# A change to a kernel

A Trainium2 kernel in raw Bass. Each change is traced through the code before it is run; then its result is given, and at the end why.

## The inputs

From the reference program:

~~~python
kernel_name = 'mk_gnn_ffn_d1_gnn_r8_0d09bc'
_drawn_inputs = setup_inputs
def setup_inputs(seed: int=0):
    np.random.seed(seed)
    _w = jnp.asarray
    def _rec_inputs():
        import jax
        import jax.numpy as jnp
        _gk = jax.random.key(seed)
        x = -0.000125 + 0.9999 * jax.random.normal(jax.random.fold_in(_gk, 1), (8192, 512), jnp.float32)
        src = jax.random.randint(jax.random.fold_in(_gk, 2), (131072,), 0, 8192, jnp.int32)
        dst = jax.random.randint(jax.random.fold_in(_gk, 3), (131072,), 0, 8192, jnp.int32)
        _o = jnp.argsort(dst, stable=True)
        src = src[_o]
        dst = dst[_o]
        edge_weight = jax.random.uniform(jax.random.fold_in(_gk, 12), (131072,), jnp.float32, 0.0, 0.999998)
        return (x, src, dst, edge_weight)
    x, src, dst, edge_weight = _rec_inputs()
    def _L0_gnn_setup():
        import jax, jax.numpy as jnp
        import numpy as np
        N_NODES = 8192
        N_EDGES = 65536
        FEAT_DIM = 512
        EMBED_DIM = 512
        key = jax.random.key(seed)
        k1, k2, k3, k4, k5 = jax.random.split(key, 5)
        x = jax.random.normal(k1, (N_NODES, FEAT_DIM), dtype=jnp.float32)
        limit = float(np.sqrt(6.0 / (EMBED_DIM + FEAT_DIM)))
        weight = jax.random.uniform(k2, (EMBED_DIM, FEAT_DIM), dtype=jnp.float32, minval=-limit, maxval=limit)
        row = jax.random.randint(k3, (N_EDGES,), 0, N_NODES, dtype=jnp.int64)
        col = jax.random.randint(k4, (N_EDGES,), 0, N_NODES, dtype=jnp.int64)
        vals = jax.random.uniform(k5, (N_EDGES,), dtype=jnp.float32)
        return {'x': x, 'weight': weight, 'row': row, 'col': col, 'vals': vals}
    _L0_gnn_all = _L0_gnn_setup()
    _L0_gnn_in = {k: v for k, v in _L0_gnn_all.items() if k in ('weight',)}
    del _L0_gnn_all
    def _L0_ffn_setup():
        import jax, jax.numpy as jnp
        import numpy as np
        MARK_AX = 0
        OP_MUL = 1
        OPCODE_BASE = 2
        ALU_LO, ALU_HI = (64, 80)
        AX_CARRY_LO, AX_CARRY_HI = (96, 112)
        OUTPUT_LO, OUTPUT_HI = (128, 144)
        NIB_A, NIB_B, RESULT, OP_START = (0, 1, 2, 3)
        GE_DIM = 160
        N_POS = 8
        N_LAYERS = 7
        OPCODE = 27
        def _decode_nibble(x16):
            return jnp.argmax(x16 > 0.5, axis=-1).astype(x16.dtype)
        key = jax.random.key(seed)
        k1, k2, k3 = jax.random.split(key, 3)
        x_bd = jax.random.uniform(k1, (4, 1024, 512), dtype=jnp.float32)
        W = jax.random.normal(k2, (N_LAYERS, GE_DIM, GE_DIM), dtype=jnp.float32) * 0.05
        b = jax.random.normal(k3, (N_LAYERS, GE_DIM), dtype=jnp.float32) * 0.01
        return {'x_bd': x_bd, 'W': W, 'b': b}
    _L0_ffn_all = _L0_ffn_setup()
    _L0_ffn_in = {k: v for k, v in _L0_ffn_all.items() if k in ('W', 'b')}
    del _L0_ffn_all
    return {'x': x, 'src': src, 'dst': dst, 'edge_weight': edge_weight, 'L0_gnn_weight': _L0_gnn_in['weight'], 'L0_ffn_W': _L0_ffn_in['W'], 'L0_ffn_b': _L0_ffn_in['b']}
def setup_inputs(seed=0):
    import zlib
    import numpy as np
    out = dict(_drawn_inputs(seed))
    spreads = {}
    factors = {}
    for name, (base, spread) in spreads.items():
        noise = np.random.default_rng([zlib.crc32(name.encode()), seed]).standard_normal(out[name].shape)
        drawn = base * np.exp(spread * noise) if base else spread * noise
        out[name] = jnp.asarray(drawn.astype(out[name].dtype))
    for name, factor in factors.items():
        out[name] = (out[name] * factor).astype(out[name].dtype)
    return out
~~~

## The kernel

This version passes the check below. Parts that the changes do not touch are left out, as marked.

~~~python
from contextlib import ExitStack
from itertools import chain, islice
import concourse.bass as bass
from concourse import mybir
F32 = mybir.dt.float32
I32 = mybir.dt.int32
I16 = mybir.dt.int16
BF16 = mybir.dt.bfloat16
# ... lines 9 to 15 stand in the diff
    T = N // P
    KD = D // P
    PARTS = 4
    NC = E // (P * PARTS)
    NS = NC + T - 1
    NSP = NC + T
    AHEAD = 8
    MORE = 2 * AHEAD
    CH = PARTS * NC
# ... lines 25 to 38 stand in the diff
    LH = L - 2
    QUARTERS = 4
    QT = T // QUARTERS
    GS = 216
    PASSES = -(-QT * P // GS)
# ... lines 44 to 49 stand in the diff
    IN_A, IN_B, IN_OP, RESULT = 0, 1, 3 + 27, 2
    NIB0, OUT0 = 64, 128
    EPS = 1e-5
# ... lines 53 to 76 left out
        for what in ("maxima", "counts", "rows"):
# ... lines 78 to 83 left out
    ON_TENSOR = ("turn", "maxima summed", "counts summed", "rows summed")
    assert sum(what == "turn" for what, _, _ in SORT_SLOTS) == TURNS
    assert sum(what == "weights" for what, _, _ in SORT_SLOTS) % 2 == 1
# ... lines 87 to 93 stand in the diff
        for g in range(2):
            for at, (what, _, _) in enumerate(SORT_SLOTS):
                if g and vector > end - 12.0 and not is_open:
                    head = at
# ... lines 98 to 113 left out
    LAST = (PARTS - 1) * NS
# ... lines 115 to 122 left out
    assert FIRST_HOTS + QT // 2 < FIRST_PACK
    BEHIND_TILE, INVERTS, HEAD = plan()
    HEAD_TURNS = sum(what == "turn" for what, _, _ in SORT_SLOTS[:HEAD])
    def slots_with_steps():
# ... lines 127 to 140 stand in the diff
        def sb(name, shape, dt=F32):
            return ctx.enter_context(nc.sbuf_tensor(name, shape, dt))
# ... lines 143 to 149 stand in the diff
        AT_IOTA = AT_EARLY + EARLY
        AT_DATA = AT_IOTA + N // 2
# ... lines 152 to 158 stand in the diff
                at[0] += n
                assert at[0] <= end, (at[0], end)
# ... lines 161 to 180 stand in the diff
        iota_n = region[:, AT_IOTA:AT_DATA].bitcast(I16)
        carve = carver(AT_DATA, AT_SORT)
        parts = [(carve(NC, I32), carve(NC), carve(NC)) for _ in range(PARTS)]
        dst_i, src_f, weight = ([part[i] for part in parts] for i in range(3))
        carve = carver(AT_SORT, AT_TAB)
# ... lines 186 to 191 left out
        carve = carver(AT_TAB, REGION)
        tile_of = carve(NSP).bitcast(I32)
        chunk_end = carve(NC).bitcast(I32)
        tile_end = carve(T).bitcast(I32)
        carve = carver(0, AT_EARLY)
# ... lines 197 to 204 left out
        carve = carver(AT_SORT, AT_TAB)
        packed = carve(2 * GS)[0:PIECES, :].rearrange("p (s n) -> p s n", s=2)
        def slot_hot(h):
            return two_hots[:, h % 2] if h else first_hot
        carve = carver(AT_DATA, AT_DATA + 3 * (PARTS - 1) * NC)
# ... lines 210 to 230 left out
        ident = sb("ident", [P, P])
        before = sb("before", [P, P])
        ones = sb("ones", [P, P])
        part_i = sb("part_i", [P, 1], I32)
        part_f = sb("part_f", [P, 1])
        odd_i = sb("odd_i", [P, 1], I32)
# ... lines 237 to 242 stand in the diff
        eps = sb("eps", [P, 1])
        x_sum = sb("x_sum", [P, T])
        x_sq = sb("x_sq", [P, T])
# ... lines 246 to 251 left out
        bias = sb("bias", [GP, 2, L - 1])
        fw_out = sb("fw_out", [GP, 2])
        b_out = sb("b_out", [1, 1])
        psum = ctx.enter_context(nc.psum_tensor("psum", [P, 8 * D], F32))
# ... lines 256 to 262 stand in the diff
            return bank(5 + 2 * (h % 2))[0:PIECES, 0:GS]
        spread_bank, out_bank = bank(6)[:, 0:GS], bank(4)[0:1, 0:2 * GS]
# ... lines 265 to 270 left out
        s_edge = [[sem(f"{what}_loaded{g}") for what in ("src", "dst", "weight")] for g in range(PARTS)]
        s_x = [sem(f"x_loaded{i}") for i in range(LOADS)]
        s_const = sem("constants")
        s_v = sem("vector_steps")
        s_sort = [sem(f"sort_steps{g}") for g in range(PARTS)]
        s_turn_k = [sem(f"keys_turned_psum{g}") for g in range(PARTS)]
        s_turn_w = [sem(f"weights_turned_psum{g}") for g in range(PARTS)]
        s_key_in = [sem(f"keys_turned{g}") for g in range(PARTS)]
        s_wgt_in = [sem(f"weights_turned{g}") for g in range(PARTS)]
        s_index = sem("parts_indexed")
        s_fin = [sem(f"staircase_steps{g}") for g in range(PARTS)]
        s_stair = [sem(f"staircase_sums{g}") for g in range(PARTS)]
        s_tab = sem("parts_tabled")
        s_sum, s_wmean, s_wc = sem("row_sums"), sem("w_means"), sem("w_centred")
# ... lines 285 to 295 stand in the diff
        s_agg = sem("tiles_added")
        s_fw, s_win, s_fb = sem("ffn_w_loaded"), sem("ffn_in_loaded"), sem("ffn_b_loaded")
        s_fz = sem("ffn_in_cleared")
# ... lines 299 to 319 left out
        s_out = sem("stored")
# ... lines 321 to 326 left out
        def counters(eng, *names):
            found = [ctx.enter_context(eng.register(name)) for name in names]
            for register in found:
                eng.reg_mov(register, 0)
            return found
# ... lines 332 to 335 left out
        def not_below_zero(eng, loaded, wanted):
            for of, to in zip(loaded, wanted):
                eng.reg_alu(to, of, 0, ALU.max)
        def row_of(g):
            return slice(32 * g, 32 * g + 1)
# ... lines 341 to 355 left out
        def _(sp):
            def load_edges(g):
                for to, given, done_by in zip((src_f[g].bitcast(I32), dst_i[g], weight[g]), (src, dst, edge_weight), s_edge[g]):
                    sp.dma_start(to, given.rearrange("(g p t) -> g p t", g=PARTS, p=P)[g]).then_inc(done_by, 16)
            def load_x(i):
# ... lines 361 to 380 stand in the diff
                    yield
                with nc.allow_non_contiguous_dma(reason="columns of the first layer, and the biases: a few hundred words"):
# ... lines 383 to 388 left out
                    for h in range(2):
                        e = slice(h * GH, (h + 1) * GH)
                        sp.dma_start(bias[0:GH, h, :], ffn_b[0:L - 1, e].rearrange("l e -> e l")).then_inc(s_fb, 16)
# ... lines 392 to 395 left out
                    sp.dma_start(b_out[:, :], ffn_b[L - 1:L, RESULT:RESULT + 1]).then_inc(s_fb, 16)
# ... lines 397 to 422 left out
            with sp.If_ne(go, 0):
                sp.wait_ge(r_added, 1)
                for h in range(QUARTERS):
                    t = slice(h * QT, (h + 1) * QT)
                    sp.dma_start(out_v[:, t, OUT0:late], x1[:, t, OUT0:late]).then_inc(r_out, 16)
                sp.wait_ge(r_out, 16 * QUARTERS)
            sp.wait_ge(s_out, 16 * (2 * QUARTERS + len(HOT_TILES)))
        @block.gpsimd
        def _(pool):
# ... lines 432 to 438 left out
            pool.affine_select(out=ident[:, :], in_=ones[:, :], compare_op=ALU.is_equal, fill=0.0, base=0,
                               pattern=[[1, P]], channel_multiplier=-1).then_inc(s_const, 1)
            pool.affine_select(out=before[:, :], in_=ones[:, :], compare_op=ALU.is_gt, fill=0.0, base=0,
# ... lines 442 to 468 stand in the diff
                pool.wait_ge(s_mark, h + 1)
                for n in range(h * QT, (h + 1) * QT):
                    pool.tensor_scalar(x1[:, n, :], x1[:, n, :], gain[:, n:n + 1], shift[:, n:n + 1],
                                       ALU.mult, ALU.add).then_inc(s_y, 1)
        @block.scalar
        def _(act):
# ... lines 475 to 477 left out
            def row_sum(a, func, bias, into):
                if sums[0] > 1:
                    act.wait_ge(s_sum, sums[0] - 1)
                act.activation(junk[:, sums[0] % 2, :], a, func, bias=bias, accum_out=into).then_inc(s_sum, 1)
# ... lines 482 to 490 left out
            def x_sums(n):
                act.wait_ge(s_x[n // LT], 16)
# ... lines 493 to 500 left out
            def x_deviations(b):
                act.wait_ge(s_sum, sums[0])
                act.activation(x_sd[:, b * LT:(b + 1) * LT], x_sq[:, b * LT:(b + 1) * LT], ACT.Sqrt, bias=eps[:, 0:1],
                               scale=1.0 / D).then_inc(s_sd, 1)
# ... lines 505 to 516 stand in the diff
                    act.wait_ge(s_rstd, n // LT + 1)
                if n >= 4:
                    act.wait_ge(s_hst[n % 4], 16 * (n // 4))
                act.activation(h_out[:, n % 4, :], bank(n % 4), ACT.Copy, scale=x_rstd[:, n:n + 1]).then_inc(s_hev, 1)
            turned_out = [0, 0]
            def turn_out(g):
                turn = turned_out[g]
                turned_out[g] += 1
                buffer = progress(turn)[1]
                act.wait_ge(s_turn_k[g], turn + 1)
                act.activation(keys[buffer], turned_keys, ACT.Copy).then_inc(s_key_in[g], 1)
                act.wait_ge(s_turn_w[g], turn + 1)
                act.activation(weights_of(g)[buffer], turned_weights, ACT.Copy).then_inc(s_wgt_in[g], 1)
            def turns_out(n):
                for tile, g, what in BEHIND_TILE:
                    if tile == n and what == "turn":
                        turn_out(g)
# ... lines 534 to 545 left out
            known = statistics()
            def some_statistics(units):
# ... lines 548 to 576 stand in the diff
            ends = counters(act, *[f"tile_end{k}" for k in range(AHEAD)])
            ended = counters(act, "tile_ended")
# ... lines 579 to 584 stand in the diff
                    act.wait_ge(s_tab, g + 1)
                if n % AHEAD == 0:
# ... lines 587 to 599 stand in the diff
                        act.wait_ge(s_ev, 2 * n)
                    act.activation(neg_mean[:, :], all_sum[:, n:n + 1], ACT.Copy, scale=-1.0 / D).then_inc(s_ev, 1)
# ... lines 602 to 612 left out
            for h in range(QUARTERS):
                for l in range(L - 1):
                    for e in range(2):
                        act.wait_ge(s_fs[e], h * (L - 1) + l + 1)
                        act.activation(act_f[:, l % 2, e, :], bank(2 * (l % 2) + e)[0:GP, 0:2 * GS], ACT.Relu,
                                       bias=bias[:, e, l:l + 1]).then_inc(s_fa[e], 1)
# ... lines 619 to 638 left out
        def _(dve):
            steps = [0]
            def step(ins):
                steps[0] += 1
                ins.then_inc(s_v, 1)
                dve.wait_ge(s_v, steps[0])
# ... lines 645 to 650 left out
            def sort_edges(g):
# ... lines 652 to 660 left out
                for what, k, j in SORT_SLOTS:
                    if what == "pack":
# ... lines 663 to 667 left out
                        dve.tensor_tensor(keys[0].bitcast(I32), keys[1].bitcast(I32), dst_i[g], ALU.bitwise_or
                                          ).then_inc(s_sort[g], 1)
# ... lines 670 to 675 stand in the diff
                        if k == 1:
                            v = a.rearrange("p (b q) -> p b q", q=4)[:, :, 2:4]
                            dve.tensor_scalar(v, v, -1.0, None, ALU.mult).then_inc(s_sort[g], 1)
                        elif k < 7:
                            u = 1 << (k - 1)
                            v = a.rearrange("p (b q) -> p b q", q=4 * u)[:, :, u:3 * u]
                            dve.tensor_scalar(v, v, -1.0, None, ALU.mult).then_inc(s_sort[g], 1)
# ... lines 683 to 687 left out
                        else:
                            u = 1 << (k - 8)
                            v = a.rearrange("p (b q) -> p b q", q=min(4 * u, NC))[:, :, u:min(3 * u, NC)]
                            dve.tensor_scalar(v, v, -1.0, None, ALU.mult).then_inc(s_sort[g], 1)
                        done += 1
                        dve.wait_ge(s_sort[g], done)
                    elif what == "keys":
# ... lines 695 to 701 left out
                        elif turns:
                            dve.wait_ge(s_wgt_in[g], turns)
# ... lines 704 to 708 left out
                    elif what == "weights":
# ... lines 710 to 716 left out
                        now = 1 - now
                        half = 1 - half
# ... lines 719 to 724 stand in the diff
                            weights_now = turned_weights
                            dve.wait_ge(s_turn_k[g], turns)
                            dve.tensor_copy(keys_now, turned_keys).then_inc(s_key_in[g], 1)
                            dve.wait_ge(s_key_in[g], turns)
# ... lines 729 to 864 left out
            def slot_hots(h):
                for i in range(QT):
                    last = hot_of_tile(h, i, slot_hot(h))
# ... lines 868 to 873 left out
            def beside_last_walk(at):
# ... lines 875 to 884 left out
                for h in range(len(PLACE)):
                    if at == PLACE[h]:
                        place_quarter(h)
# ... lines 888 to 895 stand in the diff
                for _ in range(slots):
                    next(following)
# ... lines 898 to 905 stand in the diff
                settle(dve.tensor_scalar(f_res[:, 0, :], f_res[:, 1, :], 15.0, None, ALU.min))
                dve.scalar_tensor_tensor(answer, f_res[:, 0, GS:2 * GS], 16.0, f_res[:, 0, 0:GS], ALU.mult, ALU.add
# ... lines 908 to 911 left out
            def pick(first, n, unread):
                for i in range(n):
                    last = dve.scalar_tensor_tensor(unread[:, i, :], iota_n[:, 1:GS + 1], slot_of[:, first + i:first + i + 1],
# ... lines 915 to 969 left out
            with dve.If_ne(go, 0):
                dve.wait_ge(s_out, 16 * (2 * QUARTERS + len(HOT_TILES)))
                for h in range(QUARTERS):
                    t = slice(h * QT, (h + 1) * QT)
                    with dve.Fori(1, PASSES) as m:
                        dve.reg_load(go, active[0:1, h, bass.ds(m, 1)])
                        with dve.If_ne(go, 0):
                            dve.reg_add(passes, passes, 1)
                            again(dve.tensor_scalar(slot_of[:, t], slot_of[:, t], -float(GS), None, ALU.add))
                            for i in range(QT):
                                last = hot_of_tile(h, i, two_hots[:, 0])
                            last.then_inc(r_hotf, 1)
# ... lines 982 to 991 left out
        def _(pe):
            pe.wait_ge(s_const, 5)
            def turn_w():
                pe.wait_ge(s_wc, KD)
                for k in range(KD):
# ... lines 997 to 1018 stand in the diff
                pe.wait_ge(s_sort[g], steps - 1)
                if 0 < turn <= BY_SCALAR[g]:
                    pe.wait_ge(s_key_in[g], turn)
                for b in range(NC // P):
                    last = pe.transpose(bank(KEY_BANK)[:, b * P:(b + 1) * P], keys[buffer][:, b * P:(b + 1) * P], ident[:, :])
                last.then_inc(s_turn_k[g], 1)
                pe.wait_ge(s_sort[g], steps)
                if 0 < turn <= BY_SCALAR[g]:
                    pe.wait_ge(s_wgt_in[g], turn)
                for b in range(NC // P):
                    last = pe.transpose(bank(WEIGHT_BANK)[:, b * P:(b + 1) * P],
                                        weights_of(g)[buffer][:, b * P:(b + 1) * P], ident[:, :])
                last.then_inc(s_turn_w[g], 1)
            def turn_maxima(g):
                steps, buffer = progress(TURNS)
                pe.wait_ge(s_sort[g], steps)
                for b in range(NC // P):
                    last = pe.transpose(bank(KEY_BANK)[:, b * P:(b + 1) * P], keys[buffer][:, b * P:(b + 1) * P], ident[:, :])
                last.then_inc(s_stair[g], 1)
            def sum_counts(g):
                pe.wait_ge(s_fin[g], 2)
                blocks = NC // P
# ... lines 1041 to 1043 left out
                for b in range(blocks):
                    last = pe.matmul(counted[0:T, T:T + 1], below[:, b * T:(b + 1) * T], ones[:, 0:1],
                                     start=(b == 0), stop=(b == blocks - 1))
                last.then_inc(s_stair[g], 1)
# ... lines 1048 to 1053 left out
                          start=True, stop=True).then_inc(s_stair[g], 1)
            turned = [0] * PARTS
            def of_sort(g, what):
# ... lines 1057 to 1074 stand in the diff
                        of_sort(g, what)
            def turn_layer(l):
                pe.wait_ge(s_fw, 32)
                if l >= 2:
                    pe.wait_ge(s_fwe, l - 1)
                for d in range(2):
                    for e in range(2):
                        o = d * G + e * GH
                        last = pe.transpose(turned_layer(l)[:, o:o + GH], fw_load[:, e, l, d * GH:(d + 1) * GH],
                                            ident[0:GH, 0:GH])
                last.then_inc(s_fwt, 1)
# ... lines 1086 to 1094 left out
            def sum_pack(h, hots, into):
                for i in range(QT):
                    last = pe.matmul(into, f_in[:, h * QT + i, 0:PIECES], hots[:, i, :], start=(i == 0), stop=(i == QT - 1))
# ... lines 1098 to 1108 left out
            minus_tile, chunk, tile_wanted, chunk_wanted = counters(
                pe, "minus_tile", "chunk", "tile_wanted", "chunk_wanted")
            def add_step(g, i):
# ... lines 1112 to 1118 left out
                pe.reg_alu(chunk_wanted, chunk, 0, ALU.max)
                pe.reg_alu(tile_wanted, tile, 0, ALU.max)
                slot = g * NS + i
# ... lines 1122 to 1130 stand in the diff
            for at, slots in enumerate(slots_with_steps()):
                add_step(*divmod(at, NS))
                for of_part, what in islice(following, slots):
# ... lines 1134 to 1137 left out
                for h in range(len(RANK)):
                    if at == RANK[h]:
                        rank_quarter(h)
# ... lines 1141 to 1156 stand in the diff
                    last = pe.matmul(out_bank, fw_out[:, d:d + 1], act_f[:, (L - 2) % 2, d, :],
                                     start=(d == 0), stop=(d == 1))
                return last
# ... lines 1160 to 1207 left out
            with pe.If_ne(go, 0):
                for h in range(QUARTERS):
                    with pe.Fori(1, PASSES) as m:
                        pe.reg_load(go, active[0:1, h, bass.ds(m, 1)])
                        with pe.If_ne(go, 0):
# ... lines 1213 to 1218 left out
                            for l in range(1, L - 1):
                                pe.reg_add(layers, layers, 1)
                                for d in range(2):
                                    pe.wait_ge(r_fa[d], layers)
                                    for e in range(2):
                                        last = layer(l, d, e)
                                        if d == 1:
                                            last.then_inc(r_fs[e], 1)
# ... lines 1227 to 1233 left out
def kernel(**inputs):
# ... lines 1235 to 1239 left out
    arrays, args = {}, []
    for name in _INS:
# ... lines 1242 to 1247 stand in the diff
    return r.results[0]["out_0"]
~~~

## The check

Each version is built for the chip and then run in the instruction-level simulator with its race detector on. The run must end, and the outputs must be finite and agree with the reference within bounds. A version can fail by a data race, a semaphore race, a deadlock, NaN or inf, wrong values, a read of memory that it has not written, or a refusal by the build. The simulator fills memory that was never written with NaN and refuses most reads of bytes that still belong to an earlier tile. The race detector takes semaphore waits and drains, with what follows from them, as order. Queue order serves between TensorE's matmuls and transposes, except in the row-tile case below; on another engine it does not order a compute instruction's write after an earlier compute instruction's read, whatever the distance. It also counts as data races, when nothing orders them, two engines on one PSUM bank and 32-partition quadrant, reads included; two matmuls from different row tiles of one tiling mode into one bank and quadrant; and two Pool instructions in which different Q7 cores both read or both write the same 16 partitions, the cores being counted from each operand's start partition. A wait on an engine's compute instruction covers its earlier compute instructions. Most reads of SBUF or PSUM bytes last written under another tensor's name are refused, padding included.

## Change 1, to the kernel above

~~~diff
--- before.py
+++ after.py
@@ -9,7 +9,7 @@
 ALU = mybir.AluOpType
 ACT = mybir.ActivationFunctionType
 AX_X = mybir.AxisListType.X
-def gnn_ffn(nc, x, src, dst, edge_weight, gnn_w, ffn_w, ffn_b, out):
+def gnn_ffn(nc, x, src, dst, edge_weight, gnn_w, ffn_w, ffn_b, x_blocks, out):
     P = 128
     N, D = x.shape
     E = src.shape[0]
@@ -25,14 +25,20 @@
     KEY = 13
     QB = (NC * P).bit_length() - 1
     RING = 10
+    KEPT = 32
+    STAGED_PARTS = 2
+    WIDE = T - KEPT + RING
+    SEEDS, OUTS = 3, 3
+    XS = 8
+    FILLED = 44
     SR = 8
     AGG = 4
     TURN_SLOTS = 6
-    FFN_AT = 16
+    FFN_AT = STAGED_PARTS * NC + 64
     LOADS = 16
-    FIRST_LOADS = 6
+    FIRST_LOADS = 4
     LT = T // LOADS
-    LAST_STEPS = 12
+    LAST_STEPS = 40
     L, G = ffn_w.shape[0], ffn_w.shape[1]
     GH = G // 2
     GP = 96
@@ -44,6 +50,7 @@
     HOT_TILES = [(h * QT, QT) for h in range(QUARTERS - 1)] + [(T - QT, QT // 2), (T - QT // 2, QT // 2)]
     PIECES = 7
     RANK_BEHIND = (1, 1)
+    FAR_BEHIND = 2
     SPREAD_BEHIND = 1
     PACK_BEHIND = 3
     MARK_AX, OP_MUL, OPVAL = 0, 1, 2 + 27
@@ -87,7 +94,7 @@
     def plan():
         vector_times = {"pack": 6.0, "flip": 0.3, "keys": 0.65, "weights": 0.65, "turned": 1.9, "maxima": 2.5,
                         "counts": 2.0, "rows": 2.0, "index": 0.4, "source": 0.8}
-        turn, tile, start = 0.9, 3.86, 15.5
+        turn, tile, start = 0.9, 3.43, 15.5
         vector, tensor, n, behind, inverts, b = 3.0, start, 0, [], [], 0
         end = start + T * tile + turn * (TURNS + 3)
         head, is_open = 0, False
@@ -127,14 +134,14 @@
         left = [(g, slot) for g in range(1, PARTS) for slot in SORT_SLOTS[HEAD if g == 1 else 0:]]
         def share(what):
             return {"keys": 1.0, "weights": 0.9, "turned": 0.9, "flip": 0.4, "rest": 0.5}.get(what, 0.7)
-        shares = [share(what) for _, (what, _, _) in left]
-        room = ((PARTS - 1) * NS - LAST_STEPS) / sum(shares)
-        found, at = [0] * (PARTS * NS), 0.0
-        for (g, _), of_one in zip(left, shares):
-            step = int(at * room)
-            assert step < g * NS - LAST_STEPS
-            found[step] += 1
-            at += of_one
+        found = [0] * (PARTS * NS)
+        for part in range(1, PARTS):
+            shares = [share(what) for g, (what, _, _) in left if g == part]
+            first, end = max(0, (part - 1) * NS - LAST_STEPS), part * NS - LAST_STEPS
+            room, at = (end - first) / sum(shares), 0.0
+            for of_one in shares:
+                found[first + int(at * room)] += 1
+                at += of_one
         return found
     ctx = ExitStack()
     with ctx:
@@ -143,7 +150,6 @@
         def sem(name):
             return ctx.enter_context(nc.semaphore(name))
         h_dram = nc.dram_tensor("h_rows", [N, D], F32, kind="Internal").ap()
-        x1 = sb("x1", [P, T, D])
         EARLY = 2 * LH * 2 * GP + 4 * GP + 4 * 2 * GS
         AT_S = RING * D
         AT_EARLY = AT_S + SR * P
@@ -152,7 +158,10 @@
         AT_SORT = AT_DATA + PARTS * 3 * NC
         AT_TAB = AT_SORT + 4 * NC
         REGION = AT_TAB + NSP + NC + T
-        region = sb("region", [P, REGION])
+        rows = sb("rows", [P, T * D + REGION])
+        x1 = rows[:, 0:T * D].rearrange("p (t f) -> p t f", f=D)
+        region = rows[:, T * D:T * D + REGION]
+        summed_dram = nc.dram_tensor("summed_rows", [(T - KEPT) * P, D], F32, kind="Internal").ap()
         def carver(start, end):
             at = [start]
             def carve(n, dt=F32):
@@ -161,20 +170,29 @@
                 v = region[:, at[0] - n:at[0]]
                 return v if dt == F32 else v.bitcast(dt)
             return carve
-        carve = carver(0, AT_IOTA)
-        w_load = carve(KD * D).rearrange("p (k f) -> p k f", k=KD)
+        carve = carver(0, AT_EARLY)
         wT = carve(KD * D).rearrange("p (k f) -> p k f", k=KD)
-        xT = carve(2 * D).rearrange("p (s k n) -> p s k n", s=2, k=KD)
+        all_xT = carve(XS * D)
+        xT = all_xT.rearrange("p (s k n) -> p s k n", s=XS, k=KD)
+        w_load = all_xT[:, (XS - KD) * D:XS * D].rearrange("p (k f) -> p k f", k=KD)
+        carve = carver(AT_EARLY, AT_IOTA)
         h_out = carve(4 * D).rearrange("p (s f) -> p s f", s=4)
         junk = carve(D).bitcast(BF16).rearrange("p (s f) -> p s f", s=2)
-        gathered = region[:, 0:AT_S].rearrange("p (s f) -> p s f", s=RING)
+        far_f = carve(NC)
+        wide_ring = rows[:, KEPT * D:T * D + AT_S].rearrange("p (s f) -> p s f", s=WIDE)
+        ring = region[:, 0:AT_S].rearrange("p (s f) -> p s f", s=RING)
+        def ring_of(g):
+            return (wide_ring, WIDE) if g < STAGED_PARTS else (ring, RING)
         spread = region[:, AT_S:AT_EARLY].rearrange("p (s n) -> p s n", s=SR)
         carve = carver(AT_EARLY, AT_IOTA)
-        all_fwT = carve(2 * LH * 2 * GP)[0:GP, :]
+        fwT_area = carve(2 * LH * 2 * GP)
+        all_fwT = fwT_area[0:GP, :]
+        seed_in = fwT_area[:, 0:SEEDS * D].rearrange("p (s f) -> p s f", s=SEEDS)
         fwT = all_fwT.rearrange("p (h l e) -> p h l e", h=2, l=LH)
         all_fw_in = carve(4 * GP)[0:GP, :]
         fw_in = all_fw_in.rearrange("p (s e) -> p s e", s=2)
         act_area = carve(4 * 2 * GS)
+        summed_out = act_area[:, 0:OUTS * D].rearrange("p (s f) -> p s f", s=OUTS)
         act_f = act_area[0:GP, :].rearrange("p (b h n) -> p b h n", b=2, h=2)
         first_hot = act_area.bitcast(BF16).rearrange("p (t n) -> p t n", t=QT)
         fw_load = act_f.rearrange("p b h n -> p (b h n)")[0:GH, 0:2 * LH * G].rearrange("p (h l d) -> p h l d", h=2, l=LH)
@@ -237,6 +255,9 @@
         odd_sign = sb("odd_sign", [P, 2])
         top_f = sb("top_f", [P, NC // P])
         top_i = sb("top_i", [P, NC // P], I32)
+        far_col = sb("far_col", [P, 1])
+        far_one = sb("far_one", [1, 2])
+        far_i = sb("far_i", [1, 2], I32)
         m_col = sb("m_col", [T, 1])
         last_col = sb("last_col", [T, 1])
         w_sum = sb("w_sum", [P, 2 * KD])
@@ -256,7 +277,7 @@
         banks = psum[:, 0:AGG * D].rearrange("p (t f) -> p t f", t=AGG)
         def bank(i, n=1):
             return psum[:, i * D:(i + n) * D]
-        XT_BANK, LOW_BANK, KEY_BANK, WEIGHT_BANK = 4, 4, 6, 7
+        FAR_BANK, LOW_BANK, KEY_BANK, WEIGHT_BANK = 4, 4, 6, 7
         def ranks(h):
             return bank((7, 7, 6, 4)[h])[:, 0:QT + 1]
         def pack_bank(h):
@@ -285,11 +306,17 @@
         s_wtr, s_wev = sem("w_transposed"), sem("w_evacuated")
         s_mean = sem("x_means_known")
         s_sd, s_rstd = sem("x_deviations"), sem("x_deviations_inverted")
-        s_tr, s_tev, s_mm, s_hev = sem("x_transposed"), sem("xT_ready"), sem("multiplied"), sem("h_evacuated")
+        s_xt = [sem(f"xT_loaded{j}") for j in range(XS // 2)]
+        s_mm, s_hev = sem("multiplied"), sem("h_evacuated")
+        s_far, s_far_turned, s_far_known = sem("far_column"), sem("far_turned"), sem("far_known")
         s_hst = [sem(f"h_stored{u}") for u in range(4)]
         s_gat = [sem(f"rows_gathered{k}") for k in range(RING)]
         s_landed = sem("chunks_landed")
         s_free = sem("slots_free")
+        s_fill = sem("late_rows_filled")
+        s_near = sem("needed_rows_stored")
+        s_seed_in = [sem(f"seed_rows_loaded{k}") for k in range(SEEDS)]
+        s_summed = [sem(f"summed_rows_stored{k}") for k in range(OUTS)]
         s_op = sem("spreads_ready")
         s_done = sem("steps_summed")
         s_seed = sem("banks_seeded")
@@ -361,20 +388,47 @@
                 n = T // LOADS
                 sp.dma_start(x1[:, i * n:(i + 1) * n, :],
                              x[i * n * P:(i + 1) * n * P, :].rearrange("(t p) f -> p t f", p=P)).then_inc(s_x[i], 16)
+            def load_pair(b):
+                if b >= XS // 2:
+                    sp.wait_ge(s_mm, 2 * b - XS + 2)
+                elif 2 * b >= XS - KD:
+                    sp.wait_ge(s_wtr, KD)
+                j = b % (XS // 2)
+                sp.dma_start(xT[:, 2 * j:2 * j + 2, :, :].rearrange("p s k n -> p s (k n)"),
+                             x_blocks[2 * b:2 * b + 2, :, :].rearrange("t p f -> p t f")).then_inc(s_xt[j], 16)
             sp.dma_start(w_load, gnn_w.rearrange("(k p) f -> p k f", p=P)).then_inc(s_w, 16)
             load_edges(0)
             for i in range(FIRST_LOADS):
+                if i < 2:
+                    load_pair(i)
                 load_x(i)
+            for b in range(2, XS // 2):
+                load_pair(b)
+            to_fill = iter(range(FILLED, T, 2))
+            more_x, more_edges = iter(range(FIRST_LOADS, LOADS)), iter(range(1, PARTS))
             for n in range(T):
+                if n >= FILLED:
+                    sp.wait_ge(s_fill, 16 * ((n - FILLED) // 2 + 1))
                 sp.wait_ge(s_hev, n + 1)
                 sp.dma_start(h_dram[n * P:(n + 1) * P, :], h_out[:, n % 4, :]).then_inc(s_hst[n % 4], 16)
-                batch, left = divmod(n, LT)
-                if left == 0 and FIRST_LOADS + batch < LOADS:
-                    load_x(FIRST_LOADS + batch)
-                elif left == 0 and 0 < FIRST_LOADS + batch - LOADS + 1 < PARTS:
-                    load_edges(FIRST_LOADS + batch - LOADS + 1)
+                if n % 2:
+                    if n // 2 + XS // 2 < T // 2:
+                        load_pair(n // 2 + XS // 2)
+                    late = next(to_fill, None) if n >= 2 * (LOADS - FIRST_LOADS) else None
+                    if late is not None:
+                        sp.dma_start(h_dram[late * P:(late + 2) * P, :], x[late * P:(late + 2) * P, :]).then_inc(s_fill, 16)
+                    continue
+                i = next(more_x, None)
+                if i is not None:
+                    load_x(i)
+                    continue
+                g = next(more_edges, None)
+                if g is not None:
+                    load_edges(g)
             def load_ffn():
-                sp.wait_ge(s_fz, 4)
+                sp.wait_ge(s_fz, 3)
+                for k in range(OUTS):
+                    sp.wait_ge(s_summed[k], 16 * len(range(k, STAGED_PARTS * (T - KEPT), OUTS)))
                 for h in range(2):
                     sp.dma_start(fw_load[:, h, :, :], ffn_w[1:L - 1, h * GH:(h + 1) * GH, :].rearrange("l e d -> e l d")
                                  ).then_inc(s_fw, 16)
@@ -442,27 +496,44 @@
                                pattern=[[1, P]], channel_multiplier=-1).then_inc(s_const, 1)
             pool.iota(rev[:, :], [[0, 4], [-1, 16]], base=16, channel_multiplier=0,
                       allow_small_or_imprecise_dtypes=True).then_inc(s_const, 1)
-            for u in range(4):
-                pool.wait_ge(s_hst[u], 16 * (T // 4))
             ends = counters(pool, *[f"chunk_end{k}" for k in range(MORE)])
-            ended = counters(pool, "chunk_ended")
+            ended, far_read, far = counters(pool, "chunk_ended", "rows_read", "rows_wanted")
+            held = [None]
             def slot_free(c):
                 g, i = divmod(c, NC)
-                if i == 0:
+                if held[0] != c // MORE:
                     pool.wait_ge(s_tab, g + 1)
-                if i % MORE == 0:
-                    pool.reg_load(ends, chunk_end[row_of(g), i:i + MORE])
-                not_below_zero(pool, ends[i % MORE:i % MORE + 1], ended)
-                pool.wait_ge(s_done, ended[0])
+                    pool.reg_load(ends, chunk_end[row_of(g), i // MORE * MORE:(i // MORE + 1) * MORE])
+                    held[0] = c // MORE
+                not_below_zero(pool, ends[i % MORE:i % MORE + 1], [ended])
+                pool.wait_ge(s_done, ended)
                 pool.sem_inc(s_free, 1)
+            def near_rows_stored():
+                pool.wait_ge(s_far_known, 1)
+                pool.reg_load(far_read, far_i[0:1, 1:2])
+                pool.reg_alu(far, far_read, 0, ALU.max)
+                for u in range(4):
+                    pool.wait_ge(s_hst[u], far)
+                    pool.sem_inc(s_near, 1)
             for c in range(CH):
                 g, i = divmod(c, NC)
+                into, n_slots = ring_of(g)
+                if c >= n_slots:
+                    slot_free(c - n_slots)
                 if c >= RING:
-                    slot_free(c - RING)
+                    pool.wait_ge(s_gat[c % RING], 16 * (c // RING))
                 if i == 0:
                     pool.wait_ge(s_index, g + 1)
+                if c == 0:
+                    pool.wait_ge(s_sd, LOADS)
+                    near_rows_stored()
+                if c + 1 == T - KEPT:
+                    pool.wait_ge(s_mm, T)
+                if c == NC:
+                    for u in range(4):
+                        pool.wait_ge(s_hst[u], 16 * (T // 4))
                 pool.indirect_dma_start(
-                    gathered[:, (c + 1) % RING, :], None, h_dram,
+                    into[:, (c + 1) % n_slots, :], None, h_dram,
                     bass.IndirectOffsetOnAxis(ap=dst_i[g][:, i:i + 1], axis=0),
                 ).then_inc(s_gat[c % RING], 16)
             for h in range(QUARTERS):
@@ -505,12 +576,6 @@
             def w_out(k):
                 act.wait_ge(s_wtr, k + 1)
                 act.activation(wT[:, k, :], bank(k), ACT.Copy).then_inc(s_wev, 1)
-            def xT_out(n):
-                act.wait_ge(s_tr, n + 1)
-                if n >= 2:
-                    act.wait_ge(s_mm, n - 1)
-                act.activation(xT[:, n % 2, :, :].rearrange("p k n -> p (k n)"), bank(XT_BANK + n % 2), ACT.Copy
-                               ).then_inc(s_tev, 1)
             def h_rows_out(n):
                 act.wait_ge(s_mm, n + 1)
                 if n % LT == 0:
@@ -548,29 +613,57 @@
                 for _ in range(units):
                     next(known, None)
             act.wait_ge(s_v, 1)
-            xT_out(0)
             for k in range(KD):
                 w_out(k)
-            xT_out(1)
-            some_statistics(LT)
-            xT_out(2)
-            some_statistics(LT + 2)
-            xT_out(3)
+            some_statistics(2 * LT + 2)
             for n in range(T):
-                if n > 3:
-                    xT_out(n)
-                if n > 1:
-                    h_rows_out(n - 2)
-                    turns_out(n - 2)
-                if n > 2:
-                    some_statistics(4 if n == 3 else 3)
-            for n in range(T - 2, T):
                 h_rows_out(n)
                 turns_out(n)
+                some_statistics(4)
+            OUTSIDE = T - KEPT
+            def outside(u):
+                g, n = divmod(u, T)
+                return g * OUTSIDE + n - KEPT if n >= KEPT else None
+            def load_seed(k):
+                g, n = divmod(k, OUTSIDE)
+                if g > STAGED_PARTS:
+                    return
+                mine = slice(n * P, (n + 1) * P)
+                if g:
+                    stored = k - OUTSIDE
+                    act.wait_ge(s_summed[stored % OUTS], 16 * (stored // OUTS + 1))
+                act.dma_start(seed_in[:, k % SEEDS, :], summed_dram[mine, :] if g else x[KEPT * P:, :][mine, :]
+                              ).then_inc(s_seed_in[k % SEEDS], 16)
             def seed(u):
                 if u >= AGG:
                     act.wait_ge(s_agg, u - AGG + 1)
-                act.activation(bank((u + 1) % AGG), x1[:, u % T, :], ACT.Copy).then_inc(s_seed, 1)
+                k = outside(u)
+                given = x1[:, u % T, :]
+                if k is not None and u // T <= STAGED_PARTS:
+                    act.wait_ge(s_seed_in[k % SEEDS], 16 * (k // SEEDS + 1))
+                    given = seed_in[:, k % SEEDS, :]
+                act.activation(bank((u + 1) % AGG), given, ACT.Copy).then_inc(s_seed, 1)
+            def seed_read(u):
+                k = outside(u)
+                if k is not None and u // T <= STAGED_PARTS:
+                    act.wait_ge(s_seed, u + 1)
+                    load_seed(k + SEEDS)
+            def add_up(u, n):
+                act.wait_ge(s_done, ended[0])
+                k = outside(u)
+                if k is not None and u // T < STAGED_PARTS:
+                    if k >= OUTS:
+                        act.wait_ge(s_summed[k % OUTS], 16 * (k // OUTS))
+                    act.activation(summed_out[:, k % OUTS, :], bank((u + 1) % AGG), ACT.Copy).then_inc(s_agg, 1)
+                else:
+                    act.activation(x1[:, n, :], bank((u + 1) % AGG), ACT.Copy).then_inc(s_agg, 1)
+            def put_by(u):
+                k = outside(u)
+                if k is not None and u // T < STAGED_PARTS:
+                    n = k % OUTSIDE
+                    act.wait_ge(s_agg, u + 1)
+                    act.dma_start(summed_dram[n * P:(n + 1) * P, :], summed_out[:, k % OUTS, :]
+                                  ).then_inc(s_summed[k % OUTS], 16)
             def read_pack(h):
                 act.wait_ge(s_pk, h + 1)
                 act.activation(packed[:, h % 2, :], pack_bank(h), ACT.Copy).then_inc(s_pke, 1)
@@ -579,6 +672,10 @@
             act.wait_ge(s_hev, T)
             for u in range(AGG):
                 seed(u)
+            for u in range(4):
+                act.wait_ge(s_hst[u], 16 * (T // 4))
+            for k in range(SEEDS):
+                load_seed(k)
             for u in range(PARTS * T):
                 g, n = divmod(u, T)
                 if n == 0:
@@ -587,13 +684,15 @@
                     act.reg_load(ends, tile_end[row_of(g), n:n + AHEAD])
                 not_below_zero(act, ends[n % AHEAD:n % AHEAD + 1], ended)
                 act.wait_ge(s_const, 7)
-                act.wait_ge(s_done, ended[0])
                 if g < PARTS - 1:
-                    act.activation(x1[:, n, :], bank((u + 1) % AGG), ACT.Copy).then_inc(s_agg, 1)
+                    add_up(u, n)
                 else:
+                    act.wait_ge(s_done, ended[0])
                     act.activation(x1[:, n, :], bank((u + 1) % AGG), ACT.Copy, accum_out=all_sum[:, n:n + 1]).then_inc(s_agg, 1)
                 if u + AGG < PARTS * T:
                     seed(u + AGG)
+                    seed_read(u + AGG - 1)
+                    put_by(u)
                 if g == PARTS - 1:
                     act.wait_ge(s_agg, u + 1)
                     if n:
@@ -670,6 +769,9 @@
                         dve.wait_ge(s_edge[g][2], 16)
                         dve.tensor_copy(weights_now, weight[g]).then_inc(s_sort[g], 1)
                         done += 3
+                        if g == 0:
+                            step(dve.tensor_copy(far_f, dst_i[g]))
+                            dve.tensor_reduce(far_col[:, :], far_f, AX_X, ALU.max).then_inc(s_far, 1)
                     elif what == "flip":
                         a = keys[now]
                         dve.wait_ge(s_sort[g], done)
@@ -719,6 +821,15 @@
                         keys_now, weights_now = keys[now], weights[now]
                     elif what == "turned":
                         turns += 1
+                        if g == 0 and turns == FAR_BEHIND:
+                            dve.wait_ge(s_far_turned, 1)
+                            step(dve.tensor_reduce(far_one[:, 0:1], bank(FAR_BANK)[0:1, 0:P], AX_X, ALU.max))
+                            step(dve.tensor_copy(far_i[:, 0:1], far_one[:, 0:1]))
+                            step(dve.tensor_scalar(far_i[:, 1:2], far_i[:, 0:1], 9, T // 4 - 1,
+                                                   ALU.logical_shift_right, ALU.bitwise_and))
+                            step(dve.tensor_copy(far_one[:, 1:2], far_i[:, 1:2]))
+                            dve.tensor_scalar(far_i[:, 1:2], far_one[:, 1:2], 16.0, 16.0, ALU.mult, ALU.add
+                                              ).then_inc(s_far_known, 1)
                         if turns <= BY_SCALAR[g]:
                             dve.wait_ge(s_key_in[g], turns)
                         else:
@@ -888,8 +999,6 @@
                 if at >= FIRST_HOTS:
                     next(first_hots, None)
             dve.wait_ge(s_mm, T)
-            for u in range(4):
-                dve.wait_ge(s_hst[u], 16 * (T // 4))
             following = chain(second, *[sort_edges(g) for g in range(2, PARTS)])
             for at, slots in enumerate(slots_with_steps()):
                 build(*divmod(at, NS))
@@ -898,8 +1007,14 @@
                 if at >= LAST:
                     beside_last_walk(at)
                 if at == SR:
-                    for cleared in (all_fwT, all_fw_in, bias.rearrange("p h l -> p (h l)"), fw_out[:, :]):
+                    dve.wait_ge(s_sd, LOADS)
+                    for u in range(4):
+                        dve.wait_ge(s_hst[u], 16 * (T // 4))
+                    for cleared in (all_fw_in, bias.rearrange("p h l -> p (h l)"), fw_out[:, :]):
                         dve.memset(cleared, 0.0).then_inc(s_fz, 1)
+                if at == LAST + SR + 1:
+                    dve.wait_ge(s_seed, (STAGED_PARTS + 1) * T)
+                    dve.memset(all_fwT, 0.0).then_inc(s_fz, 1)
             def answers(settle, wanted):
                 settle(dve.tensor_scalar(f_res[:, 0, :], out_bank, b_out[:, 0:1], MAGIC, ALU.add, ALU.add))
                 settle(dve.tensor_scalar(f_res[:, 1, :], f_res[:, 0, :], MAGIC, 0.0, ALU.subtract, ALU.max))
@@ -997,22 +1112,14 @@
                     for j in range(KD):
                         last = pe.transpose(bank(k)[:, j * P:(j + 1) * P], w_load[:, j, k * P:(k + 1) * P], ident[:, :])
                     last.then_inc(s_wtr, 1)
-            def turn_x(n):
-                if n % LT == 0:
-                    pe.wait_ge(s_x[n // LT], 16)
-                if n >= 2:
-                    pe.wait_ge(s_tev, n - 1)
-                for k in range(KD):
-                    last = pe.transpose(bank(XT_BANK + n % 2)[:, k * P:(k + 1) * P], x1[:, n, k * P:(k + 1) * P], ident[:, :])
-                last.then_inc(s_tr, 1)
             def multiply(n):
-                pe.wait_ge(s_tev, n + 1)
+                pe.wait_ge(s_xt[n // 2 % (XS // 2)], 16 * (n // XS + 1))
                 if n < 4:
                     pe.wait_ge(s_wev, KD)
                 else:
                     pe.wait_ge(s_hev, n - 3)
                 for k in range(KD):
-                    last = pe.matmul(bank(n % 4), xT[:, n % 2, k, :], wT[:, k, :], start=(k == 0), stop=(k == KD - 1))
+                    last = pe.matmul(bank(n % 4), xT[:, n % XS, k, :], wT[:, k, :], start=(k == 0), stop=(k == KD - 1))
                 last.then_inc(s_mm, 1)
             def turn_edges(g, turn):
                 steps, buffer = progress(turn)
@@ -1057,18 +1164,17 @@
                 if what == "turn":
                     turn_edges(g, turned[g])
                     turned[g] += 1
+                    if g == 0 and turned[g] == FAR_BEHIND - 1:
+                        pe.wait_ge(s_far, 1)
+                        pe.transpose(bank(FAR_BANK)[0:1, 0:P], far_col[:, :], ident[:, :]).then_inc(s_far_turned, 1)
                 elif what == "maxima summed":
                     turn_maxima(g)
                 elif what == "counts summed":
                     sum_counts(g)
                 elif what == "rows summed":
                     sum_rows(g)
-            turn_x(0)
-            turn_x(1)
             turn_w()
             for n in range(T):
-                if 0 < n < T - 1:
-                    turn_x(n + 1)
                 multiply(n)
                 for tile, g, what in BEHIND_TILE:
                     if tile == n:
@@ -1122,9 +1228,10 @@
                 pe.wait_ge(s_op, slot + 1)
                 pe.wait_ge(s_landed, chunk_wanted)
                 pe.wait_ge(s_seed, tile_wanted)
+                landed_in, n_slots = ring_of(g)
                 pe.matmul(banks[:, bass.ds(pe.snap(tile_wanted) % AGG, 1), :].rearrange("p t f -> p (t f)"),
                           spread[:, slot % SR, :],
-                          gathered[:, bass.ds(pe.snap(chunk_wanted) % RING, 1), :].rearrange("p s f -> p (s f)"),
+                          landed_in[:, bass.ds(pe.snap(chunk_wanted) % n_slots, 1), :].rearrange("p s f -> p (s f)"),
                           start=False, stop=True, skip_group_check=True).then_inc(s_done, 1)
             following = chain.from_iterable(((g, what) for what, _, _ in SORT_SLOTS[HEAD if g == 1 else 0:])
                                             for g in range(1, PARTS))
@@ -1141,16 +1248,16 @@
                 if at == FIRST_PACK:
                     pack_quarter(0)
             assert turned == [TURNS] * PARTS
-            rows = [slice(e * GP, (e + 1) * GP) for e in range(2)]
+            half_rows = [slice(e * GP, (e + 1) * GP) for e in range(2)]
             def halves(l):
                 return [bank(2 * (l % 2) + e)[0:GP, 0:2 * GS] for e in range(2)]
             def first_layer(e, of_pass):
                 for s in range(2):
-                    last = pe.matmul(halves(0)[e][:, s * GS:(s + 1) * GS], fw_in[0:PIECES, s, rows[e]], packed[:, of_pass, :],
+                    last = pe.matmul(halves(0)[e][:, s * GS:(s + 1) * GS], fw_in[0:PIECES, s, half_rows[e]], packed[:, of_pass, :],
                                      start=True, stop=True)
                 return last
             def layer(l, d, e):
-                return pe.matmul(halves(l)[e], fwT[:, d, l - 1, rows[e]], act_f[:, (l - 1) % 2, d, :],
+                return pe.matmul(halves(l)[e], fwT[:, d, l - 1, half_rows[e]], act_f[:, (l - 1) % 2, d, :],
                                  start=(d == 0), stop=(d == 1))
             def last_layer():
                 for d in range(2):
@@ -1242,6 +1349,11 @@
         a = _np.ascontiguousarray(inputs[name])
         arrays[f"in_{name}"] = a
         args.append(nc.dram_tensor(f"in_{name}", a.shape, _mybir.dt.from_np(a.dtype), kind="ExternalInput").ap())
+    nodes, width = inputs["x"].shape
+    blocks = _np.ascontiguousarray(_np.asarray(inputs["x"]).reshape(nodes // 128, 128, width // 128, 128).transpose(0, 3, 2, 1)
+                                   ).reshape(nodes // 128, 128, width)
+    arrays["in_x_blocks"] = blocks
+    args.append(nc.dram_tensor("in_x_blocks", blocks.shape, _mybir.dt.from_np(blocks.dtype), kind="ExternalInput").ap())
     args.append(nc.dram_tensor("out_0", inputs["x"].shape, _mybir.dt.float32, kind="ExternalOutput").ap())
     gnn_ffn(nc, *args)
     r = _run(nc, [arrays], core_ids=[0])
~~~

### Trace

1. Hunks, in diff order.
- Signature and `kernel()`: new DRAM input `x_blocks`, 128x128 blocks of x pre-transposed on the host.
- Constants: KEPT=32, WIDE=64-32+10=42, XS=8, FILLED=44, FIRST_LOADS=4, FFN_AT=2*256+64=576.
- `plan`, `slots_with_steps`: new tile time, slots shared out per part.
- Memory: x1 and region become views of `rows`. wT, xT, w_load, h_out, junk, far_f, seed_in, summed_out and both rings are re-carved. DRAM `summed_rows` is new.
- far_* tiles, FAR_BANK 4. Semaphores s_xt, s_far*, s_fill, s_near, s_seed_in, s_summed.
- SP: `load_pair`, the fills of h_dram, a new load order, `load_ffn` waits.
- Pool: near-row wait, wide ring, s_gat wait.
- ACT: xT_out removed; seeds and sums staged through DRAM.
- DVE: far maximum; memset of all_fwT moved to step 966.
- PE: turn_x removed, far transpose, slot counts per ring, rename to `half_rows`.

2. Layout. `carver(0, AT_EARLY)` ends at 10*512+8*128=6144 words; wT takes 2048 and all_xT 4096, exactly 6144. w_load is the last four xT slots. From AT_EARLY, h_out is 0..2047, junk 2048..2559 and far_f 2560..2815, inside EARLY=1920+384+1728=4032 words. seed_in needs 1536 of 1920 and summed_out 1536 of 1728. Everything fits.

3. Does an x block overwrite w_load or an xT slot still in use? Pairs 0 and 1 write slots 0..3. Pairs 2 and 3 wait `s_wtr, KD`, so the weight transposes have read w_load. Pair 4 waits `s_mm` >= 2, covering tiles 0 and 1. `multiply(n)` waits `16 * (n // XS + 1)` on s_xt[n//2%4]; a pair is not reissued on that semaphore until s_mm shows its previous tiles multiplied, so only one transfer per semaphore is in flight. The removed s_tev wait is replaced.

4. Gathers over x1 tiles 32..63: is x1 still being read? `c == 0` waits `s_sd, LOADS`; each deviation follows `act.wait_ge(s_sum, sums[0])`, so the printed statistics have read x1. Slot 32 is the first region slot and is written by c=31, where `c + 1 == T - KEPT` waits s_mm 64. That covers wT and xT.

5. Ring switch at c=512. The wide-ring region slots last held chunks 493..502. c=512 goes to ring slot 3, which held chunk 496; `slot_free(502)` covers it. c=518 goes to slot 9, holding 502, and waits for 508. PE takes the same modulus from `ring_of(g)`. Skipped calls lower the total of s_free, whose readers, if any, are left out. The new `wait_ge(s_gat[c % RING], 16 * (c // RING))` keeps one gather in flight per semaphore.

6. Near rows. `far` is 16*(((max>>9)&15)+1), and tile n is stored as number n//4+1 on s_hst[n%4]. For a maximum near 2047 the wait is 64, meaning tiles 0..15 are stored. The index format before "pack" is left out. Each DVE link has `step` or a semaphore between its instructions. PE uses bank 4 for the far transpose after s_far, and LOW_BANK's users are left out.

7. Staged sums. Seeds k=0..2 load after every h store has landed, so h_out is free under seed_in. `seed_read` waits `s_seed, u + 1` before reloading a slot. `add_up` waits `16 * (k // OUTS)` before reusing an output slot, so each s_summed semaphore has one store in flight. `load_seed` for k=32 waits s_summed[0] >= 16, issued at u=32, long before u=58. No cycle appears.

8. FFN loads wait for all 64 stored sums; the use of FFN_AT is left out. The moved all_fwT memset waits `s_seed` 192, so seed_in has no reader left, and SP now needs only three s_fz increments, all made at step 8.

9. The fills. `late = next(to_fill, None) if n >= 2 * (LOADS - FIRST_LOADS)` starts at odd n >= 24: n=25 issues the fill of tiles 44 and 45, n=27 that of 46 and 47, and n=43 that of 62 and 63. Ten DMAs all carry `.then_inc(s_fill, 16)`. At n=44 SP executes `sp.wait_ge(s_fill, 16 * ((n - FILLED) // 2 + 1))`, which asks for 16. Is only the first fill able to supply that 16?

10. Between n=25 and n=44 SP's waits are s_hev, and s_mm inside `load_pair`; none mentions s_fill. So no wait on s_fill itself has shown a fill landed when n=44 waits for 16 of a possible 160. The Trainium skill's DMA page says the 16 increments come from engines that finish independently, that DMAs through one engine are not ordered in their writes, and that a wait on a semaphore shared by DMAs in flight can pass before the earlier DMA has landed. Unless something else shows the first fill landed, the increment of the fill of tiles 46 and 47 can meet the wait meant for tiles 44 and 45.

11. Does another line order them? ACT's h_out reuse waits s_hst, which the stores raise. PE and Pool do not touch s_fill. The next waits, 32 at n=46 up to 160 at n=62, raise the same question until the last, which asks for the full total. No printed wait on s_fill separates the fills. The other new DMA streams (s_xt, s_seed_in, s_summed) each have a semaphore per slot or pair of slots; this one does not.

12. Consequence in memory: if the wait is ambiguous, the store of `h_dram[44*128:45*128]` may be unordered with the fill of the same bytes. That would also be a write-write race, but it would stem from the wait itself, which is met first.

13. Weighing. Ring switch, staging and overlays close on printed waits. If step 10 holds, it holds on every schedule, since it rests on order and not on timing. The forecast is a semaphore race on s_fill at tile 44; the DRAM write-write race it permits ranks second, and a pass would need the checker to take same-queue DMA completions as ordered.

Verdict before the run: it fails with a semaphore race (chance of passing: 27 in 100).

### Result

The version passed the check.

## Why change 1 passed

A near version was refused by the build:

~~~text
loaded_wait: it waits on a semaphore against a value that is loaded from memory and that nothing bounds; a chip waits for ever on a negative one: load it with value_load(min_val=, max_val=), which asserts them, or wait against max(value, 0): ['Pool_rows_wanted']
~~~

From that version to this one:

~~~diff
--- before.py
+++ after.py
@@ -31,4 +31,5 @@
     SEEDS, OUTS = 3, 3
     XS = 8
+    FILLED = 44
     SR = 8
     AGG = 4
@@ -313,4 +314,5 @@
         s_landed = sem("chunks_landed")
         s_free = sem("slots_free")
+        s_fill = sem("late_rows_filled")
         s_near = sem("needed_rows_stored")
         s_seed_in = [sem(f"seed_rows_loaded{k}") for k in range(SEEDS)]
@@ -403,6 +405,9 @@
             for b in range(2, XS // 2):
                 load_pair(b)
+            to_fill = iter(range(FILLED, T, 2))
             more_x, more_edges = iter(range(FIRST_LOADS, LOADS)), iter(range(1, PARTS))
             for n in range(T):
+                if n >= FILLED:
+                    sp.wait_ge(s_fill, 16 * ((n - FILLED) // 2 + 1))
                 sp.wait_ge(s_hev, n + 1)
                 sp.dma_start(h_dram[n * P:(n + 1) * P, :], h_out[:, n % 4, :]).then_inc(s_hst[n % 4], 16)
@@ -410,4 +415,7 @@
                     if n // 2 + XS // 2 < T // 2:
                         load_pair(n // 2 + XS // 2)
+                    late = next(to_fill, None) if n >= 2 * (LOADS - FIRST_LOADS) else None
+                    if late is not None:
+                        sp.dma_start(h_dram[late * P:(late + 2) * P, :], x[late * P:(late + 2) * P, :]).then_inc(s_fill, 16)
                     continue
                 i = next(more_x, None)
@@ -490,5 +498,5 @@
                       allow_small_or_imprecise_dtypes=True).then_inc(s_const, 1)
             ends = counters(pool, *[f"chunk_end{k}" for k in range(MORE)])
-            ended, far = counters(pool, "chunk_ended", "rows_wanted")
+            ended, far_read, far = counters(pool, "chunk_ended", "rows_read", "rows_wanted")
             held = [None]
             def slot_free(c):
@@ -503,6 +511,6 @@
             def near_rows_stored():
                 pool.wait_ge(s_far_known, 1)
-                pool.reg_load(far, far_i[0:1, 1:2])
-                pool.reg_alu(far, far, 16, ALU.max)
+                pool.reg_load(far_read, far_i[0:1, 1:2])
+                pool.reg_alu(far, far_read, 0, ALU.max)
                 for u in range(4):
                     pool.wait_ge(s_hst[u], far)
~~~

The wait that could most easily have broken is Pool's on `far`, a number the kernel computes and reads back. `pool.reg_alu(far, far_read, 0, ALU.max)` keeps it legal: the load goes to `far_read`, and the waited register gets only max(value, 0). The near version loaded into `far` and wrote `pool.reg_alu(far, far, 16, ALU.max)`. The message names `Pool_rows_wanted` as loaded and bounded by nothing. The rule comes from the message. Its in-place maximum was likely not recognised; whether the shared register or the constant 16 decided it is not run. DVE's mask keeps the number in 16..256, but the refusal shows that did not count.

The value is right too: for a maximum near 2047 it is 64, which covers tiles 0..15, and `if c == NC:` waits for all stores before part 1.

The reused x1 rows hold. At the ring switch, chunk 512 lands where 496 lay, behind `slot_free(c - n_slots)` for 502. Wide slots 0..8 last hold chunks 503..511 of part 1, and slots 9..31 chunks 470..492. Part 2 writes x1 tiles 32..63 only after `act.wait_ge(s_done, ended[0])`, whose count is past all of part 1's steps.

The trace in hindsight. The forecast was wrong. Step 13 failed: it turned step 10's reading of the DMA page's warning on `sp.wait_ge(s_fill, 16 * ((n - FILLED) // 2 + 1))` into a forecast that the checker would report a semaphore race. The counts hold: ten fills, issued at n=25 to 43, and the first wait asks for 16. By the DMA page each engine's increment lands after its earlier writes, so that store's full count covers those seven fills, and each later wait on s_fill is met in the same way by a later store; the pass does not show how the checker counted it. The same holds on a chip by the page, so neither a wait that passes early nor the write-write overlap of step 12 is open here.

Step 6 checked the value of `far` but never asked whether a loaded register may be waited on. The code answered: `not_below_zero` and PE's `chunk_wanted` both put max(value, 0) in a second register. Step 5 closed the region slots but did not follow chunks 503..511 in x1's rows.

To carry over. Where a change adds a semaphore wait on a register loaded from memory, check that the waited register is a separate one holding max(loaded, 0), or that it is loaded with value_load(min_val=, max_val=). Where several DMAs in flight share a semaphore with intermediate waits, check first whether the waiting engine already knows, through a wait on a later DMA of the same queue and engines, that the counted ones have landed.
